# A change to a kernel

A Trainium2 kernel in Tile for eight cores. Each change is traced through the code before it is run; then its result is given, and at the end why.

## The inputs

From the reference program:

~~~python
kernel_name = 'mk_adj_preln_d2_adj_512_76e627'
~~~

The reference program's inputs, by name, type and shape, before any split over the cores:

~~~text
x: bfloat16 [4096, 512]
adj: bfloat16 [4096, 4096]
L0_gnn_W: bfloat16 [512, 512]
L1_gnn_weight: bfloat16 [512, 512]
L1_gnn_bias: bfloat16 [512]
L1_gnn_node_w: bfloat16 [512, 1]
L1_gnn_edge_w: bfloat16 [512, 512]
~~~

## The kernel

This version passes the check below.

~~~python
import contextlib
from concourse import bass, mybir, masks
AF = mybir.ActivationFunctionType
OP = mybir.AluOpType
AX = mybir.AxisListType
BF = mybir.dt.bfloat16
F32 = mybir.dt.float32
NB = 4
CLIP = 0.99999988079071044921875
ZMAX = 8.31776618957519531250
LNSET = "natural_log_exp_and_others"
def input_shard_spec():
    c = ("core_a", "core_b", "hbm")
    return {"x": (c, None), "adj": (c, None)}
def kernel(tc, ins, outs):
    nc = tc.nc
    x, adj, out = ins["x"], ins["adj"], outs[0]
    with (
        tc.sbuf_pool(name="st", bufs=1) as st,
        tc.sbuf_pool(name="wk", bufs=1) as wk,
        tc.sbuf_pool(name="ov", bufs=1) as ov,
        tc.psum_pool(name="ps", bufs=1) as ps,
    ):
        xs = st.tile([128, NB, 512], BF, name="xs")
        w0 = ov.tile([128, 4, 512], BF, name="w0", offset=20480)
        we = ov.tile([128, 4, 512], BF, name="we", offset=65792)
        w1 = ov.tile([128, 4, 512], BF, name="w1", offset=69888)
        nw = st.tile([128, 512], BF, name="nw")
        bi = st.tile([128, 512], BF, name="bi")
        ab = [st.tile([128, 8, NB, 128], BF, name="ab%d" % b) for b in range(NB)]
        idb = st.tile([128, 128], BF, name="idb")
        idf = st.tile([128, 128], F32, name="idf")
        onf = st.tile([128, 128], F32, name="onf")
        cst = st.tile([128, 2], F32, name="cst")
        heA = [st.tile([128, 8, 512], BF, name="heA%d" % b) for b in range(NB)]
        supA = [st.tile([128, 8, 514], BF, name="supA%d" % b) for b in range(NB)]
        at = [ov.tile([128, 32, 128], BF, name="at%d" % b, offset=b * 8192) for b in range(NB)]
        xA = [ov.tile([128, 8, 516], BF, name="xA%d" % k, offset=32768 + k * 8256) for k in range(NB)]
        wu = ov.tile([128, 512], BF, name="wu", offset=0)
        nc.vector.memset(wu[:], 1.0)
        for k in range(NB):
            nc.sync.dma_start(out=xs[:, k, :], in_=x[k * 128:(k + 1) * 128, :])
        nc.sync.dma_start(out=w0[:], in_=ins["L0_gnn_W"].rearrange("(k p) d -> p k d", p=128))
        def behind(dma, ins_):
            if ins_ is not None:
                tc.add_manual_dep(dma.ins, ins_.ins.name, mybir.DependencyInfo(mybir.DependencyClass.Sync, mybir.DependencyReason.DATA), reason="queue order")
        def load_adj(b, after=None):
            behind(nc.sync.dma_start(out=ab[b][:].rearrange("p r k c -> p (r k c)"), in_=adj[b * 128:(b + 1) * 128, :]), after)
        def load_rest(after):
            behind(nc.sync.dma_start(out=we[:], in_=ins["L1_gnn_edge_w"].rearrange("(k p) d -> p k d", p=128)), after)
            behind(nc.sync.dma_start(out=w1[:], in_=ins["L1_gnn_weight"].rearrange("(k p) d -> p k d", p=128)), after)
            behind(nc.sync.dma_start(out=nw[:], in_=ins["L1_gnn_node_w"][:, :].rearrange("d o -> o d").broadcast_to([128, 512])), after)
            behind(nc.sync.dma_start(out=bi[:], in_=ins["L1_gnn_bias"][:].unsqueeze(0).broadcast_to([128, 512])), after)
        load_adj(0)
        load_adj(1)
        load_adj(2)
        masks.make_identity(nc, idb[:])
        masks.make_identity(nc, idf[:])
        nc.vector.memset(onf[:], 1.0)
        nc.vector.memset(cst[:, 0:1], 1e-5)
        nc.vector.memset(cst[:, 1:2], 1.0)
        eps, one = cst[:, 0:1], cst[:, 1:2]
        nc.scalar.preload_act_table_set(LNSET)
        def small(name, n=1, bufs=2):
            return wk.tile([128, n], F32, name=name, tag=name, bufs=bufs)
        def tr_ps(name):
            return ps.tile([128, 1024], BF, name=name, tag="tr", bufs=2)
        def acc_ps(name):
            return ps.tile([128, 512], F32, name=name, tag="acc", bufs=4)
        def mm_ps(name):
            return ps.tile([128, 512], F32, name=name, tag="mm", bufs=2)
        shared = [t[:] for t in (*xA, *heA, *supA)]
        ET = mybir.EngineType
        with contextlib.ExitStack() as stk:
            stk.enter_context(tc.manual_schedule(engines={ET.PE, ET.DVE, ET.Activation}))
            ccs = stk.enter_context(contextlib.ExitStack())
            cc = ccs.enter_context(tc.collective(replica_groups=[list(range(8))], shared_outs=shared, sems=12))
            sx, sh, ss = (cc.sems[4 * i:4 * i + 4] for i in range(3))
            def gather(dst, src, sem, pat="R p f -> S p R f"):
                n = cc.remote_dma_broadcast_einops(dst, src, remote_sem=sem, repeat=pat)
                cc.wait_inc(sem, n, acquire=[dst])
            mv = small("mv", 2 * NB, 1)
            hh = small("hh", NB, 1)
            qq = small("qq", NB, 1)
            h0 = {}
            t0s = {}
            mxp = {}
            hs = []
            wp = mm_ps("wp")
            for i in range(9):
                nc.tensor.matmul(wp[:], wu[:, 0:128], wu[:], start=True, stop=True)
            def stat(k):
                s6 = small("s6", 6)
                nc.vector.bn_stats(s6[:], xs[:, k, :])
                nc.vector.bn_aggr(mv[:, 2 * k:2 * k + 2], s6[:])
            def relu0(k):
                h = wk.tile([128, 512], BF, name="h", tag="h", bufs=2)
                nc.vector.tensor_scalar(h[:], xs[:, k, :], mv[:, 2 * k:2 * k + 1], 0.0, op0=OP.subtract, op1=OP.max)
                tp = tr_ps("tpx")
                for d in range(4):
                    nc.tensor.transpose(tp[:, d * 128:(d + 1) * 128], h[:, d * 128:(d + 1) * 128], idb[:])
                h0[k], t0s[k] = h, tp
            def sqh(k):
                jk2 = wk.tile([128, 512], BF, name="jk2", tag="jk2", bufs=1)
                nc.scalar.activation(jk2[:], h0[k][:], AF.Square, accum_out=hh[:, k:k + 1])
            def mxk(k):
                hT = wk.tile([128, 512], BF, name="hT", tag="hT", bufs=2)
                nc.vector.tensor_copy(hT[:], t0s[k][:, 0:512])
                mp = acc_ps("mxp") if k < 2 else mm_ps("mxp")
                for d in range(4):
                    nc.tensor.matmul(mp[:], hT[:, d * 128:(d + 1) * 128], w0[:, d, :], start=d == 0, stop=d == 3)
                mxp[k] = mp
            def sqm(k):
                jk2 = wk.tile([128, 512], BF, name="jk2", tag="jk2", bufs=1)
                nc.scalar.activation(jk2[:], mxp[k][:], AF.Square, accum_out=qq[:, k:k + 1])
            sent = {}
            def scal(p):
                ks = slice(2 * p, 2 * p + 2)
                vv = mv[:].rearrange("p (k t) -> p k t", t=2)[:, ks, 1]
                lnv = small("lnv", 2)
                nc.scalar.activation(lnv[:], vv, AF.Ln, bias=eps)
                r2 = small("r2", 2)
                nc.scalar.activation(r2[:], lnv[:], AF.Exp, scale=-1.0)
                yield
                xn2 = small("xn2", 2)
                nc.vector.tensor_mul(xn2[:], hh[:, ks], r2[:])
                nc.vector.tensor_scalar_max(xn2[:], xn2[:], 1e-20)
                yield
                lx = small("lx", 2)
                nc.scalar.activation(lx[:], xn2[:], AF.Ln)
                cx = small("cx", 2)
                nc.scalar.activation(cx[:], lx[:], AF.Exp, scale=0.5)
                yield
                nc.vector.tensor_scalar_min(cx[:], cx[:], CLIP)
                yield
                l1 = small("l1", 2)
                l2 = small("l2", 2)
                nc.scalar.activation(l1[:], cx[:], AF.Ln, bias=one)
                nc.scalar.activation(l2[:], cx[:], AF.Ln, bias=one, scale=-1.0)
                yield
                ar = small("ar", 4)
                nc.vector.tensor_sub(ar[:, 0:2], l1[:], l2[:])
                nc.vector.tensor_sub(ar[:, 2:4], l2[:], l1[:])
                yield
                mn2 = small("mn2", 2)
                nz = small("nz", 2)
                nc.vector.tensor_mul(mn2[:], qq[:, ks], r2[:])
                nc.vector.tensor_scalar_max(mn2[:], mn2[:], 1e-20)
                nc.vector.tensor_scalar(nz[:], mn2[:], 1e-20, 0.5, op0=OP.is_gt, op1=OP.mult)
                lm = small("lm", 2)
                nc.scalar.activation(lm[:], mn2[:], AF.Ln)
                yield
                dl = small("dl", 4)
                nc.vector.tensor_sub(dl[:, 0:2], lm[:], lx[:])
                nc.vector.scalar_tensor_tensor(dl[:, 2:4], lm[:], -1.0, lnv[:], op0=OP.mult, op1=OP.subtract)
                yield
                rr = small("rr", 4)
                nc.scalar.activation(rr[:], dl[:], AF.Exp, scale=0.5)
                yield
                ag = small("ag", 4)
                nc.vector.tensor_mul(ag[:, 0:2], rr[:, 0:2], ar[:, 0:2])
                nc.vector.tensor_mul(ag[:, 2:4], rr[:, 0:2], ar[:, 2:4])
                nc.vector.tensor_mul(nz[:], nz[:], rr[:, 2:4])
                ee = small("ee", 4)
                nc.scalar.activation(ee[:], ag[:], AF.Exp)
                yield
                cf = small("cf", 2)
                gm = small("gm", 2)
                nc.vector.tensor_sub(cf[:], ee[:, 0:2], ee[:, 2:4])
                nc.vector.tensor_add(gm[:], ee[:, 0:2], ee[:, 2:4])
                nc.vector.tensor_mul(cf[:], cf[:], nz[:])
                nc.vector.tensor_scalar(gm[:], gm[:], 0.5, 1e-15 - 1.0, op0=OP.mult, op1=OP.max)
                sks = []
                for j in range(2):
                    k = 2 * p + j
                    sk = ov.tile([128, 516], BF, name="xsend%d" % k, offset=24576 + k * 1056)
                    nc.gpsimd.memset(sk[:, 258:260], 1.0)
                    sks.append(sk)
                    nc.scalar.mul(sk[:, 260:516], mxp[k][:, 256:512], cf[:, j:j + 1])
                    nc.vector.tensor_copy(sk[:, 256:257], gm[:, j:j + 1])
                    nc.vector.tensor_scalar_mul(sk[:, 0:256], mxp[k][:, 0:256], cf[:, j:j + 1])
                    sent[k] = nc.vector.tensor_sub(sk[:, 257:258], gm[:, j:j + 1], sk[:, 256:257])
                    gather(xA[k][:], sk[:], sx[k])
                    yield
            def trans(b, ks=range(NB), eng=None, tag="tr"):
                for k in ks:
                    tp = ps.tile([128, 1024], BF, name="tpa", tag=tag, bufs=2)
                    for r in range(8):
                        nc.tensor.transpose(tp[:, r * 128:(r + 1) * 128], ab[b][:, r, k, :], idb[:])
                    dst = at[b][:, k * 8:(k + 1) * 8, :].rearrange("p r c -> p (r c)")
                    if (k % 2 if eng is None else eng):
                        nc.scalar.copy(dst, tp[:])
                    else:
                        nc.vector.tensor_copy(dst, tp[:])
            def step(g, n=1):
                for _ in range(n):
                    while next(g, 1) == 0:
                        pass
            def both(ga, na, gb, nb):
                while na > 0 or nb > 0:
                    if na > 0:
                        na -= next(ga, 99) != 0
                    if nb > 0:
                        nb -= next(gb, 99) != 0
            stat(0)
            relu0(0)
            sqh(0)
            stat(1)
            relu0(1)
            sqh(1)
            mxk(0)
            g = scal(0)
            step(g)
            stat(2)
            mxk(1)
            step(g)
            step(g)
            sqm(0)
            step(g)
            step(g)
            sqm(1)
            relu0(2)
            step(g)
            step(g)
            step(g)
            mxk(2)
            step(g)
            step(g)
            step(g)
            step(g, 99)
            sqh(2)
            stat(3)
            relu0(3)
            trans(0, (0,), 1)
            sqh(3)
            mxk(3)
            trans(1, (0,), 0)
            trans(0, (1,), 1)
            g = scal(1)
            trans(1, (1,), 0)
            sqm(2)
            step(g)
            sqm(3)
            load_adj(3, sent[1])
            def blocks(dst, src):
                for p in range(4):
                    for a in range(4):
                        nc.sync.dma_start(out=dst[32 * a:32 * a + 32, p * 1024:(p + 1) * 1024], in_=src[32 * p:32 * p + 32, a * 1024:(a + 1) * 1024])
            def turn(dst, src, t0):
                nc.vector.transpose(dst[:].rearrange("p (a i t) -> p t a i", a=4, t=32)[:, t0:t0 + 8], src.rearrange("p (t a j) -> p t a j", t=8, a=4))
            a5 = {}
            def transd(b, q):
                if q == 0:
                    a5[b] = ov.tile([128, 4096], BF, name="a5_%d" % b, offset=73984 + 8192 * (b - 2))
                turn(a5[b], ab[b][:].rearrange("p r k c -> p (r k c)")[:, q * 1024:(q + 1) * 1024], 8 * q)
                if q == 3:
                    blocks(at[b][:].rearrange("p t c -> p (t c)"), a5[b])
            accs = {}
            def aggr(b, k):
                if k == 0:
                    accs[b] = tuple(ps.tile([128, 512], F32, name=n, tag="tr" if b == 2 else "acc", bufs=2 if b == 2 else 4) for n in ("accL", "accR"))
                aL, aR = accs[b]
                for r in range(8):
                    lw = at[b][:, k * 8 + r, :] if b < 2 else at[b][:].rearrange("p t c -> p (t c)").rearrange("p (c t) -> p t c", t=32)[:, r * 4 + k]
                    s, e = k + r == 0, k * 8 + r == 31
                    nc.tensor.matmul(aL[:, 0:259], lw, xA[k][:, r, 0:259], start=s, stop=e)
                    nc.tensor.matmul(aR[:, 0:256], lw, xA[k][:, r, 260:516], start=s, stop=e)
            nsc = [small("nsc%d" % b, 1, 1) for b in range(NB)]
            x2, heS, supS = {}, {}, {}
            def late(b):
                x2[b] = ov.tile([128, 512], F32, name="x2_%d" % b, offset=73984 + b * 2048)
                heS[b] = ov.tile([128, 512], BF, name="heS%d" % b, offset=82176 + b * 1024)
                supS[b] = ov.tile([128, 514], BF, name="supS%d" % b, offset=86272 + b * 1056)
            hts = {}
            def mida(b):
                aL, aR = accs[b]
                rs = wk.tile([128, 512], F32, name="rs", tag="rs", bufs=2)
                jk2 = wk.tile([128, 512], BF, name="jk2", tag="jk2", bufs=1)
                n2 = small("n2", 2)
                nc.scalar.activation(jk2[:, 0:256], aL[:, 0:256], AF.Square, accum_out=n2[:, 0:1])
                yield 0
                nc.scalar.activation(jk2[:, 256:512], aR[:, 0:256], AF.Square, accum_out=n2[:, 1:2])
                yield 0
                da = small("da", 3)
                pos = small("pos")
                sg = small("sg")
                rd = small("rd")
                rd2 = small("rd2")
                ha = small("ha")
                nc.vector.tensor_copy(da[:, 1:3], aL[:, 257:259])
                yield 0
                nc.vector.tensor_add(da[:, 0:1], aL[:, 256:257], da[:, 1:2])
                yield 0
                nc.vector.tensor_scalar(ha[:], da[:, 2:3], 0.0, 2.0, op0=OP.is_ge, op1=OP.mult)
                yield 0
                nc.vector.tensor_scalar(pos[:], da[:, 0:1], 0.0, 2.0, op0=OP.is_ge, op1=OP.mult)
                yield 0
                nc.vector.tensor_scalar_add(ha[:], ha[:], -1.0)
                yield 0
                nc.vector.tensor_scalar_add(pos[:], pos[:], -1.0)
                yield 0
                nc.vector.tensor_mul(sg[:], pos[:], ha[:])
                yield 0
                nc.vector.tensor_scalar(rd[:], da[:, 0:1], pos[:], 1e-10, op0=OP.mult, op1=OP.max)
                yield 0
                nc.vector.tensor_scalar(ha[:], da[:, 2:3], ha[:], 0.5, op0=OP.mult, op1=OP.mult)
                yield 0
                nc.vector.reciprocal(rd[:], rd[:])
                yield 0
                nc.scalar.activation(rs[:, 0:256], aL[:, 0:256], AF.Relu, scale=sg[:])
                yield 0
                nc.vector.tensor_scalar(rs[:, 256:512], aR[:, 0:256], sg[:], 0.0, op0=OP.mult, op1=OP.max)
                yield 0
                nc.vector.scalar_tensor_tensor(rd2[:], rd[:], -1.0, rd[:], op0=OP.mult, op1=OP.mult)
                yield 0
                yield 1
                pp = small("pp")
                q2 = small("q2", 2)
                sqr = small("sqr")
                nc.vector.tensor_scalar(sqr[:], n2[:, 0:1], n2[:, 1:2], rd2[:], op0=OP.add, op1=OP.mult)
                yield 0
                nc.vector.tensor_scalar(q2[:, 0:1], sqr[:], 1.0, 1e-10, op0=OP.add, op1=OP.max)
                yield 0
                nc.vector.tensor_scalar(q2[:, 1:2], sqr[:], -1.0, 1e-37, op0=OP.mult, op1=OP.max)
                yield 0
                yield 1
                lq = small("lq", 2)
                nc.scalar.activation(lq[:], q2[:], AF.Ln)
                yield 0
                sq = small("sq", 2)
                nc.scalar.activation(sq[:], lq[:], AF.Exp, scale=0.5)
                yield 0
                jk3 = wk.tile([128, 512], BF, name="jk2", tag="jk2", bufs=1)
                nc.scalar.activation(jk3[:], rs[:], AF.Square, accum_out=pp[:])
                yield 0
                yield 1
                f = small("f")
                nc.vector.tensor_scalar_add(f[:], sq[:, 0:1], 1.0)
                yield 0
                nc.vector.reciprocal(f[:], f[:])
                yield 0
                na = small("na")
                nc.vector.tensor_scalar(na[:], f[:], sq[:, 1:2], 1e-10, op0=OP.mult, op1=OP.max)
                yield 0
                c = small("c")
                nc.vector.tensor_scalar_min(c[:], na[:], CLIP)
                yield 0
                nc.vector.reciprocal(na[:], na[:])
                yield 0
                t1 = small("t1")
                nc.vector.tensor_scalar(t1[:], f[:], rd[:], na[:], op0=OP.mult, op1=OP.mult)
                yield 0
                yield 1
                la = small("la")
                lb = small("lb")
                nc.scalar.activation(la[:], c[:], AF.Ln, bias=one)
                yield 0
                nc.scalar.activation(lb[:], c[:], AF.Ln, bias=one, scale=-1.0)
                yield 0
                nc.vector.tensor_scalar_max(pp[:], pp[:], 1e-37)
                yield 0
                rp = small("rp")
                nc.scalar.activation(rp[:], pp[:], AF.Ln)
                yield 0
                nc.scalar.activation(rp[:], rp[:], AF.Exp, scale=0.5)
                yield 0
                yield 1
                z = small("z")
                nc.vector.tensor_scalar(z[:], la[:], lb[:], ha[:], op0=OP.subtract, op1=OP.mult)
                yield 0
                kz = small("kz", 2)
                nc.vector.tensor_scalar(kz[:, 0:1], z[:], ZMAX, t1[:], op0=OP.min, op1=OP.mult)
                yield 0
                un = small("un")
                nc.vector.tensor_scalar(un[:], kz[:, 0:1], rp[:], 1e-10, op0=OP.mult, op1=OP.max)
                yield 0
                nc.vector.tensor_scalar_mul(kz[:, 1:2], kz[:, 0:1], -1.0)
                yield 0
                yield 1
                ev = small("ev")
                nc.scalar.activation(ev[:], un[:], AF.Exp, scale=-2.0)
                yield 0
                yield 1
                dn = small("dn")
                nc.vector.scalar_tensor_tensor(dn[:], ev[:], 1.0, un[:], op0=OP.add, op1=OP.mult)
                yield 0
                nu = small("nu")
                nc.vector.tensor_scalar(nu[:], ev[:], kz[:, 1:2], kz[:, 0:1], op0=OP.mult, op1=OP.add)
                yield 0
                nc.vector.reciprocal(dn[:], dn[:])
                yield 0
                nc.vector.tensor_mul(nu[:], nu[:], dn[:])
                yield 0
                yield 1
                nc.vector.scalar_tensor_tensor(x2[b][:], rs[:], nu[:], xs[:, b, :], op0=OP.mult, op1=OP.add)
                yield 0
                s6 = small("s6", 6)
                nc.vector.bn_stats(s6[:], x2[b][:])
                yield 0
                m2 = small("m2", 2)
                nc.vector.bn_aggr(m2[:], s6[:])
                yield 0
                yield 1
                lv = small("lv")
                nc.scalar.activation(lv[:], m2[:, 1:2], AF.Ln, bias=eps)
                yield 0
                rsd = small("rsd")
                nc.scalar.activation(rsd[:], lv[:], AF.Exp, scale=-0.5)
                yield 0
                yield 1
                nmr = small("nmr")
                nc.vector.scalar_tensor_tensor(nmr[:], m2[:, 0:1], -1.0, rsd[:], op0=OP.mult, op1=OP.mult)
                yield 0
                h = wk.tile([128, 512], BF, name="h", tag="h", bufs=2)
                nc.scalar.activation(h[:], x2[b][:], AF.Relu, bias=nmr[:], scale=rsd[:])
                yield 0
                nc.gpsimd.tensor_tensor(x2[b][:], x2[b][:], bi[:], op=OP.add)
                yield 0
                hs.append(h)
            tps = {}
            def midt(b):
                tp = ps.tile([128, 1024], BF, name="tph", tag="mm", bufs=2)
                for d in range(4):
                    nc.tensor.transpose(tp[:, d * 128:(d + 1) * 128], hs[b][:, d * 128:(d + 1) * 128], idb[:])
                tps["t", b] = tp
            def midtc(b):
                hT = wk.tile([128, 512], BF, name="hT", tag="hT", bufs=2)
                nc.scalar.copy(hT[:], tps["t", b][:, 0:512])
                hts[b] = hT
            def midb(b):
                hT = hts[b]
                hp = mm_ps("hp")
                for m in range(4):
                    for d in range(4):
                        nc.tensor.matmul(hp[:, m * 128:(m + 1) * 128], we[:, d, m * 128:(m + 1) * 128], hT[:, d * 128:(d + 1) * 128], start=d == 0, stop=d == 3)
                tps["b", b] = hp
            def midbc(b):
                nc.scalar.copy(heS[b][:], tps["b", b][:])
                gather(heA[b][:], heS[b][:], sh[b])
            def nodew(b):
                jk = wk.tile([128, 512], BF, name="jk", tag="jk", bufs=1)
                nc.vector.tensor_tensor_reduce(jk[:], hs[b][:], nw[:], 1.0, 0.0, OP.mult, OP.add, accum_out=nsc[b][:])
                nc.vector.tensor_copy(supS[b][:, 512:513], nsc[b][:])
                nc.vector.tensor_sub(supS[b][:, 513:514], nsc[b][:], supS[b][:, 512:513])
            def midc(b):
                hT = hts[b]
                sp = mm_ps("sp")
                for d in range(4):
                    nc.tensor.matmul(sp[:], hT[:, d * 128:(d + 1) * 128], w1[:, d, :], start=d == 0, stop=d == 3)
                tps["c", b] = sp
            def midcc(b):
                nc.scalar.copy(supS[b][:, 0:512], tps["c", b][:])
                gather(supA[b][:], supS[b][:], ss[b])
            es = {}
            cm = [small("cm%d" % b, 8, 1) for b in range(NB)]
            mks = {}
            def mask(b, k):
                mk = ov.tile([128, 8, 128], BF, name="mk", tag="mk", bufs=3, offset=49152)
                nc.vector.tensor_scalar(mk[:], ab[b][:, :, k, :], 0.0, -9e15, op0=OP.is_le, op1=OP.mult)
                mks[b, k] = mk
            def edge(b, k, g=None, n=2):
                if (b, k) not in mks:
                    mask(b, k)
                mk = mks[b, k]
                es[b, k] = ov.tile([128, 1024], F32, name="es%d_%d" % (b, k), offset=(b % 3) * 16384 + k * 4096)
                for f in range(2):
                    ep = acc_ps("ep")
                    for m in range(4):
                        nc.tensor.matmul(ep[:], heS[b][:, m * 128:(m + 1) * 128], heA[k][:, 4 * f:4 * f + 4, m * 128:(m + 1) * 128], start=m == 0, stop=m == 3)
                    nc.vector.tensor_tensor_reduce(
                        es[b, k][:, f * 512:(f + 1) * 512], ep[:], mk[:, 4 * f:4 * f + 4, :].rearrange("p r c -> p (r c)"),
                        1.0, -3e38, OP.add, OP.max, accum_out=cm[b][:, 2 * k + f:2 * k + f + 1])
                    if g is not None:
                        step(g, n)
            natt = []
            def node():
                sa = small("sa", 32, 1)
                for k in range(NB):
                    nc.vector.tensor_add(sa[:, k * 8:(k + 1) * 8], supA[k][:, :, 512], supA[k][:, :, 513])
                m1 = small("m1", 1, 1)
                nc.vector.tensor_reduce(m1[:], sa[:], axis=AX.X, op=OP.max)
                yield
                tpm = mm_ps("tpm")
                nc.tensor.transpose(tpm[0:1, 0:128], m1[:], idf[:])
                g1 = small("g1", 1, 1)
                nc.vector.tensor_reduce(g1[0:1, :], tpm[0:1, 0:128], axis=AX.X, op=OP.max, negate=True)
                yield
                bp = mm_ps("bp")
                nc.tensor.matmul(bp[:, 0:1], onf[0:1, :], g1[0:1, :], start=True, stop=True)
                ng = small("ng", 1, 1)
                nc.vector.tensor_copy(ng[:], bp[:, 0:1])
                se = small("se", 1, 1)
                nc.scalar.activation(sa[:], sa[:], AF.Exp, bias=ng[:], accum_out=se[:])
                for b in range(NB):
                    a = small("natt%d" % b, 1, 1)
                    nc.scalar.activation(a[:], nsc[b][:], AF.Exp, bias=ng[:])
                    natt.append(a)
                yield
                tb = mm_ps("tb")
                nc.tensor.matmul(tb[:, 0:1], onf[:], se[:], start=True, stop=True)
                rt = small("rt", 1, 1)
                nc.vector.reciprocal(rt[:], tb[:, 0:1])
                for b in range(NB):
                    nc.vector.tensor_mul(natt[b][:], natt[b][:], rt[:])
                yield
            pvs = {}
            dss = {}
            nms = {}
            pts = {}
            ebs = {}
            def expo(b, k):
                if k == 0:
                    nms[b] = small("nm")
                    nc.vector.tensor_reduce(nms[b][:], cm[b][:], axis=AX.X, op=OP.max, negate=True)
                    dss[b] = small("ds", 4)
                eb = ov.tile([128, 8, 128], BF, name="eb", tag="eb", bufs=4, offset=55296)
                nc.scalar.activation(eb[:].rearrange("p r c -> p (r c)"), es[b, k][:], AF.Exp, bias=nms[b][:], accum_out=dss[b][:, k:k + 1])
                ebs[b, k] = eb
            def mula(b, k):
                eb = ebs[b, k]
                nc.vector.tensor_mul(eb[:], eb[:], ab[b][:, :, k, :])
            def tran(b, k):
                eb = ebs[b, k]
                tp = tr_ps("tpp")
                for r in range(8):
                    nc.tensor.transpose(tp[:, r * 128:(r + 1) * 128], eb[:, r, :], idb[:])
                pt = ov.tile([128, 1024], BF, name="pt", tag="pt", bufs=4, offset=65792)
                nc.vector.tensor_copy(pt[:], tp[:])
                pts[b, k] = pt
            p5, p6 = {}, {}
            def trand(b, k):
                if k == 0:
                    p5[b] = ov.tile([128, 4096], BF, name="p5_%d" % b, offset=16384 * (b - 1))
                    p6[b] = ov.tile([128, 4096], BF, name="p6_%d" % b, offset=16384 * (b - 1) + 8192)
                turn(p5[b], ebs[b, k][:].rearrange("p r c -> p (r c)"), 8 * k)
                if k == NB - 1:
                    blocks(p6[b], p5[b])
            dens = {}
            def fin(b, c0, c1, pv):
                n = c1 - c0
                ob = wk.tile([128, 512], BF, name="ob", tag="h", bufs=2)
                nc.vector.scalar_tensor_tensor(ob[:, 0:n], pv[:, 0:n], dens[b][:], x2[b][:, c0:c1], op0=OP.mult, op1=OP.add)
                dst = heA[b][:].rearrange("p r c -> p (r c)")[:, 8 * c0:8 * c1].rearrange("p (r c) -> p r c", r=8)
                i = so[b] if c0 == 0 else so[NB]
                m = cc2.remote_dma_broadcast_einops(dst, ob[:, 0:n], remote_sem=i, repeat="R p f -> S p R f")
                cc2.wait_inc(i, m, acquire=[dst])
                nc.sync.dma_start(out=out.rearrange("(r k p) d -> k p r d", p=128, k=NB)[b][:, :, c0:c1], in_=dst)
            def pvm(b, k, c0=0, c1=512):
                if k == 0:
                    pvs[b] = mm_ps("pv")
                pv = pvs[b]
                for r in range(8):
                    lw = pts[b, k][:, r * 128:(r + 1) * 128] if b < 2 else p6[b][:].rearrange("p (c t) -> p t c", t=32)[:, k * 8 + r]
                    nc.tensor.matmul(pv[:, 0:c1 - c0], lw, supA[k][:, r, c0:c1], start=k + r == 0, stop=k * 8 + r == 31)
                if k == NB - 1:
                    if c0 == 0:
                        den = small("den")
                        nc.vector.tensor_reduce(den[:], dss[b][:], axis=AX.X, op=OP.add)
                        nc.vector.reciprocal(den[:], den[:])
                        nc.vector.tensor_mul(den[:], den[:], natt[b][:])
                        dens[b] = den
                    fin(b, c0, c1, pv)
            def run(*gs):
                live = list(gs)
                while live:
                    live = [q for q in live if next(q, live) is not live]
            step(g, 99)
            load_rest(sent[3])
            aggr(0, 0)
            aggr(1, 0)
            trans(0, (2,), 0)
            trans(1, (2,), 1)
            aggr(0, 1)
            trans(0, (3,), 0)
            trans(1, (3,), 1)
            aggr(1, 1)
            for b in (2, 3):
                for q in range(4):
                    transd(b, q)
            for b in range(NB):
                late(b)
            aggr(0, 2)
            aggr(0, 3)
            g0 = mida(0)
            step(g0, 5)
            aggr(1, 2)
            aggr(1, 3)
            g1 = mida(1)
            both(g0, 99, g1, 6)
            for k in range(NB):
                aggr(2, k)
            g2 = mida(2)
            midt(0)
            step(g1)
            midtc(0)
            step(g1)
            nodew(0)
            aggr(3, 0)
            midb(0)
            both(g1, 2, g2, 2)
            midbc(0)
            both(g1, 99, g2, 2)
            aggr(3, 1)
            aggr(3, 2)
            midt(1)
            step(g2, 1)
            midtc(1)
            step(g2, 1)
            nodew(1)
            step(g2, 1)
            mask(0, 0)
            step(g2, 1)
            aggr(3, 3)
            midb(1)
            mask(1, 0)
            step(g2, 1)
            midbc(1)
            step(g2, 99)
            mask(0, 1)
            g3 = mida(3)
            midc(0)
            step(g3)
            midcc(0)
            step(g3)
            edge(0, 0)
            midt(2)
            step(g3)
            midtc(2)
            step(g3)
            edge(1, 0, g3, 1)
            midb(2)
            midc(1)
            midbc(2)
            step(g3)
            midcc(1)
            edge(0, 1, g3, 1)
            step(g3, 99)
            edge(1, 1)
            nodew(2)
            midc(2)
            midcc(2)
            edge(2, 0)
            midt(3)
            midtc(3)
            nodew(3)
            edge(2, 1)
            midb(3)
            midbc(3)
            midc(3)
            midcc(3)
            edge(0, 2)
            edge(1, 2)
            edge(2, 2)
            edge(0, 3)
            steps = [(b, k) for b in range(NB) for k in range(NB)]
            expo(0, 0)
            edge(1, 3)
            expo(0, 1)
            mula(0, 0)
            edge(2, 3)
            expo(0, 2)
            mula(0, 1)
            gn = node()
            step(gn)
            edge(3, 0)
            expo(0, 3)
            mula(0, 2)
            edge(3, 1)
            step(gn)
            mula(0, 3)
            edge(3, 2)
            step(gn)
            tran(0, 0)
            edge(3, 3)
            step(gn)
            ccs.close()
            cc2 = stk.enter_context(tc.collective(replica_groups=[list(range(8))], shared_outs=[t[:] for t in heA], sems=5))
            so = cc2.sems
            tran(0, 1)
            for n in range(8):
                if n < 6:
                    tran(*steps[n + 2])
                expo(*steps[n + 4])
                mula(*steps[n + 4])
                if n >= 4:
                    trand(*steps[n + 4])
                pvm(*steps[n])
            for n in range(12, 16):
                expo(*steps[n])
                mula(*steps[n])
                trand(*steps[n])
            for k in range(NB):
                pvm(2, k)
            for c0 in (0, 256):
                for k in range(NB):
                    pvm(3, k, c0, c0 + 256)
~~~

## The check

Each version is built for the chip and then run in the instruction-level simulator with its race detector on. The run must end, and the outputs must be finite and agree with the reference within bounds. A version can fail by a data race, a semaphore race, a deadlock, NaN or inf, wrong values, a read of memory that it has not written, or a refusal by the build. The simulator fills memory that was never written with NaN and refuses most reads of bytes that still belong to an earlier tile. Tile gives a tile its slot at its first write; tiles of one tag take their slots in the order in which the code first writes them, while other ready work may be reordered; a deadlock over slots is found when the kernel is built.

## Change 1, to the kernel above

~~~diff
--- before.py
+++ after.py
@@ -53,7 +53,6 @@
             behind(nc.sync.dma_start(out=bi[:], in_=ins["L1_gnn_bias"][:].unsqueeze(0).broadcast_to([128, 512])), after)
         load_adj(0)
         load_adj(1)
-        load_adj(2)
         masks.make_identity(nc, idb[:])
         masks.make_identity(nc, idf[:])
         nc.vector.memset(onf[:], 1.0)
@@ -228,24 +227,25 @@
             step(g)
             step(g)
             step(g, 99)
-            sqh(2)
+            load_adj(2, sent[1])
+            trans(0, (0,), 1)
+            trans(1, (0,), 0)
             stat(3)
             relu0(3)
-            trans(0, (0,), 1)
+            sqh(2)
+            mxk(3)
             sqh(3)
-            mxk(3)
-            trans(1, (0,), 0)
             trans(0, (1,), 1)
             g = scal(1)
+            step(g)
+            sqm(2)
             trans(1, (1,), 0)
-            sqm(2)
-            step(g)
             sqm(3)
             load_adj(3, sent[1])
             def blocks(dst, src):
                 for p in range(4):
                     for a in range(4):
-                        nc.sync.dma_start(out=dst[32 * a:32 * a + 32, p * 1024:(p + 1) * 1024], in_=src[32 * p:32 * p + 32, a * 1024:(a + 1) * 1024])
+                        (nc.sync if (p + a) % 2 else nc.gpsimd).dma_start(out=dst[32 * a:32 * a + 32, p * 1024:(p + 1) * 1024], in_=src[32 * p:32 * p + 32, a * 1024:(a + 1) * 1024])
             def turn(dst, src, t0):
                 nc.vector.transpose(dst[:].rearrange("p (a i t) -> p t a i", a=4, t=32)[:, t0:t0 + 8], src.rearrange("p (t a j) -> p t a j", t=8, a=4))
             a5 = {}
@@ -464,7 +464,7 @@
                 mk = mks[b, k]
                 es[b, k] = ov.tile([128, 1024], F32, name="es%d_%d" % (b, k), offset=(b % 3) * 16384 + k * 4096)
                 for f in range(2):
-                    ep = acc_ps("ep")
+                    ep = ps.tile([128, 512], F32, name="ep", tag="tr" if b == 1 and k < 2 else "acc", bufs=2 if b == 1 and k < 2 else 4)
                     for m in range(4):
                         nc.tensor.matmul(ep[:], heS[b][:, m * 128:(m + 1) * 128], heA[k][:, 4 * f:4 * f + 4, m * 128:(m + 1) * 128], start=m == 0, stop=m == 3)
                     nc.vector.tensor_tensor_reduce(
@@ -513,7 +513,7 @@
                     nms[b] = small("nm")
                     nc.vector.tensor_reduce(nms[b][:], cm[b][:], axis=AX.X, op=OP.max, negate=True)
                     dss[b] = small("ds", 4)
-                eb = ov.tile([128, 8, 128], BF, name="eb", tag="eb", bufs=4, offset=55296)
+                eb = ov.tile([128, 8, 128], BF, name="eb", tag="eb", bufs=5, offset=55296)
                 nc.scalar.activation(eb[:].rearrange("p r c -> p (r c)"), es[b, k][:], AF.Exp, bias=nms[b][:], accum_out=dss[b][:, k:k + 1])
                 ebs[b, k] = eb
             def mula(b, k):
@@ -525,7 +525,7 @@
                 for r in range(8):
                     nc.tensor.transpose(tp[:, r * 128:(r + 1) * 128], eb[:, r, :], idb[:])
                 pt = ov.tile([128, 1024], BF, name="pt", tag="pt", bufs=4, offset=65792)
-                nc.vector.tensor_copy(pt[:], tp[:])
+                nc.scalar.copy(pt[:], tp[:])
                 pts[b, k] = pt
             p5, p6 = {}, {}
             def trand(b, k):
@@ -574,13 +574,14 @@
             trans(0, (3,), 0)
             trans(1, (3,), 1)
             aggr(1, 1)
-            for b in (2, 3):
-                for q in range(4):
-                    transd(b, q)
+            for q in range(4):
+                transd(2, q)
+            aggr(0, 2)
+            aggr(0, 3)
+            for q in range(4):
+                transd(3, q)
             for b in range(NB):
                 late(b)
-            aggr(0, 2)
-            aggr(0, 3)
             g0 = mida(0)
             step(g0, 5)
             aggr(1, 2)
@@ -663,34 +664,42 @@
             gn = node()
             step(gn)
             edge(3, 0)
+            tran(0, 0)
             expo(0, 3)
             mula(0, 2)
             edge(3, 1)
             step(gn)
+            tran(0, 1)
+            expo(1, 0)
             mula(0, 3)
             edge(3, 2)
             step(gn)
-            tran(0, 0)
+            tran(0, 2)
+            expo(1, 1)
+            mula(1, 0)
             edge(3, 3)
             step(gn)
             ccs.close()
             cc2 = stk.enter_context(tc.collective(replica_groups=[list(range(8))], shared_outs=[t[:] for t in heA], sems=5))
             so = cc2.sems
-            tran(0, 1)
-            for n in range(8):
-                if n < 6:
-                    tran(*steps[n + 2])
-                expo(*steps[n + 4])
-                mula(*steps[n + 4])
-                if n >= 4:
-                    trand(*steps[n + 4])
+            tran(0, 3)
+            expo(1, 2)
+            mula(1, 1)
+            for n in range(NB):
+                tran(1, n)
+                pvm(0, n)
+                expo(*steps[n + 7])
+                mula(*steps[n + 6])
+                if n >= 2:
+                    trand(*steps[n + 6])
+            for n in range(4, 10):
                 pvm(*steps[n])
-            for n in range(12, 16):
-                expo(*steps[n])
-                mula(*steps[n])
-                trand(*steps[n])
-            for k in range(NB):
-                pvm(2, k)
+                if n + 7 < 16:
+                    expo(*steps[n + 7])
+                mula(*steps[n + 6])
+                trand(*steps[n + 6])
+            pvm(2, 2)
+            pvm(2, 3)
             for c0 in (0, 256):
                 for k in range(NB):
                     pvm(3, k, c0, c0 + 256)
~~~

### Trace

1. The hunks, in order.
 - (a) `load_adj(2)` leaves the preamble.
 - (b) It returns after `step(g, 99)`, behind `sent[1]`. `trans(0/1,(0,))`, `sqh(2)`, `mxk(3)`, `step(g)` and `sqm(2)` are reordered, touching tags `tr`, `h`, `jk2` and `mm`.
 - (c) In `blocks`, half of the 16 DMAs move to the gpsimd queue.
 - (d) `ep` for b == 1, k < 2 takes tag `tr` instead of `acc`.
 - (e) `eb` goes from 4 to 5 slots at offset 55296.
 - (f) The `pt` copy moves from DVE to ACT.
 - (g) `aggr(0,2)` and `aggr(0,3)` move between the two `transd` groups.
 - (h) The tail is re-pipelined: `tran`, `expo`, `mula`, `trand` and `pvm` shift relative to each other. This touches `eb`, `pt`, `ds`, `nm`, `es`, `p5`, `p6` and `mm`.

2. (a) and (b), the load. Is `sent[1]` set when `load_adj(2, sent[1])` runs? `step(g, 99)` exhausts `scal(0)`, which fills `sent[0]` and `sent[1]`. The first reader of `ab[2]` is `transd(2, 0)`, much later. Closed.

3. (b), the slots. The `tr` order is now tpx2, tpa(0,0), tpa(1,0), tpx3, tpa(0,1), tpa(1,1), with two slots.
 - tpx3 needs tpa(0,0) or tpa(1,0) copied. That is `nc.scalar.copy`, emitted before it.
 - tpa(0,1) needs tpa(1,0), copied by DVE before `stat(3)`.
 - `h` has two slots: h2 and h3 are both live until `sqh(2)` and `sqh(3)`, and h3 takes h1's slot, whose last reader is `sqh(1)`.
 - `g = scal(1); step(g)` stops at the first yield and reads, of `mv`, `hh` and `qq`, only `mv`, filled by `stat(2)` and `stat(3)` above. `qq` is read only under the later `step(g, 99)`, after `sqm(3)`.

 All of these waits point backwards.

4. (c). Does a gpsimd DMA break a hardware rule? The source and destination are both SBUF, bf16, with partitions in dim 0 (32 rows of 1024), with no transpose flag and no cast. The Trainium skill's DMA page ties transpose to the hardware path, but a plain copy may issue from GpSimd. The 16 pieces cover disjoint rectangles of `dst`, and Tile makes the matmuls wait for each. Legal.

5. (d). `ep` is 512 fp32 = 2 KiB, the same size as a `tr` tile. `accs[2]` holds both `tr` slots until `mida(2)` has read them, and `step(g2, 99)` precedes `edge(1, 0, g3, 1)`. The next `tr` user is `tran(0, 0)`, after `edge(1,1)`. Closed.

6. (e). Five slots of 2048 bytes end at 55296 + 10240 = 65536, below `pt` at 65792. The new slot covers 63488..65536, inside `xA[3]` (57536..65792), last read by `aggr(3, 3)`. That is before `expo(0, 0)`.

7. (f). `nc.scalar.copy` from PSUM to SBUF in bf16 is legal for ACT. (g) moves PE work only; the DVE order of the turns is unchanged.

8. (h), `eb` reuse. Number the steps 0..15; expo e needs tran/trand e−5 emitted earlier.
 - expo5 follows tran0, and expo7 (n=0) follows tran2.
 - expo9 (n=2) follows tran4 (n=0), and expo12 (n=5) follows tran7 (n=3).
 - expo13 (n=6) follows trand8 (n=2), and expo15 (n=8) follows trand10 (n=4).

 Each closes.

9. (h), `es` against `p5`. trand8 (n=2) writes `p5[2]` at 16384 over `es[1,0]` and `es[1,1]`; even expo7, the last reader of `es[1,*]`, is at n=0. trand12 (n=6) writes `p5[3]` at 32768 over `es[2,0]` and `es[2,1]`; even expo11, the last reader of `es[2,*]`, is at n=4. Closed.

10. (h), `pt`. It has four slots, and tran4 stands before `pvm(0, 0)` at n=0. ACT's copy into pt4 waits for the matmuls that read pt0. Those stand on PE right after tran4's transposes, and they need pt0 and an `mm` slot, nothing from pt4. So PE proceeds and frees the slot: an inverted wait, but no cycle.

11. (h), the other rotating tags opened by `expo`: `nms[b] = small("nm")` and `dss[b] = small("ds", 4)`. `small` defaults to `bufs=2`, so `ds` has two slots: dss[0] in one, dss[1] in the other, and dss[2] needs dss[0] released.
 - For `nm`, the last reader of nms[0] is expo3, long before. That one closes.
 - For `ds`, the last reader of dss[0] is `nc.vector.tensor_reduce(den[:], dss[b][:], ...)` in `pvm(0, 3)`, under `if k == NB - 1`. It now runs at n=3.
 - The first write of dss[2] is `accum_out=dss[b][:, k:k + 1]` in `expo(2, 0)`, which is `expo(*steps[n + 7])` at n=1.

 In the old loop `expo(*steps[n + 4])` reached steps[8] at n=4, after `pvm(0, 3)` at n=3, so the wait pointed backwards. Now it points forwards. Is there a cycle?

12. The queues, held in code order by `manual_schedule(engines={ET.PE, ET.DVE, ET.Activation})`:
 - ACT at n=1: pt5 copy, then expo8, which waits for a `ds` slot, that is, for DVE's reduce of dss[0].
 - DVE at n=1: mula7. At n=2: `mula(*steps[8])`, which multiplies `ebs[2, 0]`, the output of expo8; then trand8. At n=3: the `den` reduce of dss[0].

 The reduce stands behind mula8 on DVE. mula8 waits for expo8 on ACT, and expo8 waits for the reduce. The nms[2] reduce is emitted before expo8 and is no help, and mula8 has no other source of eb8. The cycle is closed.

13. Could DVE run the `den` reduce ahead of mula8? Reordering is for engines outside the manual set, and DVE is in it. Could dss[2] avoid the slot? The tag, `bufs=2` and three tiles in order leave no third place. The same shape appears again: expo12 (n=5) opens dss[3], while dss[1] is read at `pvm(1, 3)` (n=7), behind mula12 (n=6).

14. The rest of (h): `pvm(2, *)` starts at n=8, after p6[2]'s blocks at n=5. The semaphores `so` and the `fin` calls are as before, and node's `mm` tiles are done before the loop. Nothing there fails earlier.

15. Weighing. Hunks (a) to (g) close. The `ds` rotation makes ACT wait on a DVE instruction that sits behind another DVE instruction waiting on ACT, on every schedule that keeps the two queues in code order. It is a slot deadlock, so it should surface when the kernel is built, before any value is computed. The forecast is a deadlock.

Verdict before the run: it deadlocks (chance of passing: 4 in 100).

### Result

The version deadlocked.

~~~text
concourse.bass_interp.DeadlockException: Deadlock detected!
Tile ds_1666 (needed by I-1668, InstActivation from kernel.py::517) is waiting for a slot of tag 'ds' (without tag= or offset=, a tile's tag is its name) of pool 'wk' (bufs=2); all of that tag's slots are held by ds_1429, ds_1536.
If the tiles on a line above must be live at the same time, raise bufs= for their tag or give some of them another tag.
Core 0, ins I-1680, InstTensorCopy from kernel.py::528 deadlocked waiting for instruction I-1668, InstActivation from kernel.py::517 to start in instruction I-1680
Core 0, ins I-1690, InstActivation from kernel.py::517 deadlocked waiting for instruction I-1680, InstTensorCopy from kernel.py::528 to start in instruction I-1690
Core 0, ins I-1690, InstActivation from kernel.py::517 deadlocked waiting for instruction I-1668, InstActivation from kernel.py::517 to start in instruction I-1690
Core 0, ins I-1691, InstTensorTensor from kernel.py::521 deadlocked waiting for instruction I-1668, InstActivation from kernel.py::517 to complete in instruction I-1691
Core 0, ins I-1694, InstStreamTranspose from kernel.py::250 deadlocked waiting for instruction I-1668, InstActivation from kernel.py::517 to complete in instruction I-1694
Core 0, ins I-1694, InstStreamTranspose from kernel.py::250 deadlocked waiting for instruction I-1691, InstTensorTensor from kernel.py::521 to complete in instruction I-1694
Core 0, ins I-1705, InstTensorCopy from kernel.py::528 deadlocked waiting for instruction I-1680, InstTensorCopy from kernel.py::528 to start in instruction I-1705
Core 0, ins I-1705, InstTensorCopy from kernel.py::528 deadlocked waiting for instruction I-1690, InstActivation from kernel.py::517 to start in instruction I-1705
Core 0, ins I-1715, InstTensorReduce from kernel.py::558 deadlocked waiting for instruction I-1694, InstStreamTranspose from kernel.py::250 to start in instruction I-1715
Core 0, ins I-1716, InstReciprocal from kernels/tile_own_f8a1f43d54
~~~

## Trying a fix

Steps 11 and 12 found it: I-1668 (expo8) lacks the third 'ds' slot; I-1691 (mula8) and I-1694 (trand8) stand before I-1715, dss[0]'s reduce. Three slots admit dss[2]; dss[3] at n=5 then reuses the slot freed at n=3, closing step 13's repeat and keeping the pipeline.

~~~diff
--- before.py
+++ after.py
@@ -513,5 +513,5 @@
                     nms[b] = small("nm")
                     nc.vector.tensor_reduce(nms[b][:], cm[b][:], axis=AX.X, op=OP.max, negate=True)
-                    dss[b] = small("ds", 4)
+                    dss[b] = small("ds", 4, 3)
                 eb = ov.tile([128, 8, 128], BF, name="eb", tag="eb", bufs=5, offset=55296)
                 nc.scalar.activation(eb[:].rearrange("p r c -> p (r c)"), es[b, k][:], AF.Exp, bias=nms[b][:], accum_out=dss[b][:, k:k + 1])
~~~

With bufs=3, expo8 starts without the reduce, and expo12 waits only for dss[0], reduced at n=3. Tags nm, den, eb, pt and tr wait backwards, or for matmuls that need nothing behind the wait. The new slot holds 16 bytes per partition before padding, against roughly two KiB left by a count of the pools. The remaining risk is a fault in the half of the block copies moved to gpsimd, which the deadlock could have hidden. Chance of passing: 88 in 100.

The patched version passed the check.

The pass confirms that the `ds` rotation was the only fault the check finds here; the patched version was not run on a chip. The patch cures the fault: `dss[2]` gets a slot of its own, and `dss[3]` waits only for a reduce that stands earlier in the code. It gives up no hunk and no overlap, only one more small slot. No hunk was tested alone, so none is proven by itself.

## Why change 1 failed

The rule comes from the message and the code: a tile of a rotating tag must not wait for a release that, on an engine held in code order, stands behind work that depends on the instruction waiting for that tile.

Before the change `expo(2, 0)` stood at n=4, after `pvm(0, 3)` at n=3. That order, not the default `bufs=2`, protected `small("ds", 4)`.

On a chip. The build stops while the instructions are being ordered, so no program exists and nothing reaches a chip.

The trace in hindsight. Steps 11 and 12 decided it: the `ds` count, then the DVE order that puts `mula(2, 0)` ahead of the `den` reduce.

Step 8 stands: "expo13 (n=6) follows trand8 (n=2)" and "expo12 (n=5) follows tran7 (n=3)" both hold on a recount.

Step 13's second instance holds for two slots: `expo(3, 0)` at n=5, `pvm(1, 3)` at n=7. With three slots `dss[3]` takes the place of `dss[0]`, whose reduce is at n=3, so the wait points backwards.

The failing run stopped in the build with expo8 still waiting, so it left what stands behind expo8 in steps 8 and 9 untested, and none of the closures in steps 2 to 10 was checked for races or values. The patched version keeps all of those hunks, step 10's inverted `pt` wait included, and its pass agrees with them.

To carry over. When a software-pipelined loop issues a producer further ahead, recount every rotating tag that producer opens, including small statistics tiles with a default `bufs=2`, and check whether the last reader of the oldest tile now stands behind work that needs that producer's output on an in-order engine.
